# Layer-two gather loop on the GpSimd queue: a paced memset after each unit with its own buffer and semaphore, and a semaphore taken back from the table loads

A Trainium2 kernel in raw Bass, reviewed for correctness before it was run.

## The reference

~~~python
import numpy as np
import jax
import jax.numpy as jnp
def _softmax(x, axis=-1):
    return jax.nn.softmax(x, axis=axis)
def _gelu(x):
    return jax.nn.gelu(x, approximate=True)
def _silu(x):
    return jax.nn.silu(x)
def _sigmoid(x):
    return jax.nn.sigmoid(x)
def _layernorm(x, axis=-1, eps=1e-05):
    m = jnp.mean(x, axis=axis, keepdims=True)
    v = jnp.var(x, axis=axis, keepdims=True)
    return (x - m) / jnp.sqrt(v + eps)
def _scatter_add(tgt, idx, src, axis=0):
    return tgt.at[idx].add(src)
def _segment_sum(src, seg, n):
    return jax.ops.segment_sum(src, seg, n)
kernel_name = 'mk_gnn_preln_d2_gnn_r64_73597c'
def setup_inputs(seed: int=0):
    np.random.seed(seed)
    _w = jnp.asarray
    def _rec_inputs():
        import jax
        import jax.numpy as jnp
        _gk = jax.random.key(seed)
        x = -0.000202 + 1 * jax.random.normal(jax.random.fold_in(_gk, 1), (100000, 128), jnp.float32)
        src = jax.random.randint(jax.random.fold_in(_gk, 2), (50000,), 0, 100000, jnp.int32)
        dst = jax.random.randint(jax.random.fold_in(_gk, 3), (50000,), 0, 100000, jnp.int32)
        _o = jnp.argsort(dst, stable=True)
        src = src[_o]
        dst = dst[_o]
        edge_type_200 = jax.random.randint(jax.random.fold_in(_gk, 13), (50000,), 0, 200, jnp.int32)
        return (x, src, dst, edge_type_200)
    x, src, dst, edge_type_200 = _rec_inputs()
    def _L0_gnn_setup():
        import jax, jax.numpy as jnp
        import numpy as np
        N = 50000
        E = 500000
        R = 200
        DIN = 128
        DREL = 128
        DOUT = 128
        SLOPE = 0.01
        key = jax.random.key(seed)
        ks = jax.random.split(key, 6)
        x = jax.random.normal(ks[0], (N, DIN), dtype=jnp.float32)
        relation_embedding = jax.random.normal(ks[1], (R, DREL), dtype=jnp.float32)
        edge_index = jax.random.randint(ks[2], (2, E), 0, N, dtype=jnp.int32)
        edge_type = jax.random.randint(ks[3], (E,), 0, R, dtype=jnp.int32)
        W1 = jax.random.normal(ks[4], (2 * DIN + DREL, DOUT), dtype=jnp.float32) * 0.05
        b1 = jnp.zeros((DOUT,), dtype=jnp.float32)
        w2 = jax.random.normal(ks[5], (DOUT,), dtype=jnp.float32) * 0.05
        return {'x': x, 'relation_embedding': relation_embedding, 'W1': W1, 'b1': b1, 'w2': w2, 'edge_index': edge_index, 'edge_type': edge_type}
    _L0_gnn_all = _L0_gnn_setup()
    _L0_gnn_in = {k: v for k, v in _L0_gnn_all.items() if k in ('relation_embedding', 'W1', 'b1', 'w2')}
    del _L0_gnn_all
    def _L1_gnn_setup():
        import jax, jax.numpy as jnp
        import numpy as np
        N_NODES = 100000
        N_EDGES = 25000
        D_FEAT = 128
        key = jax.random.key(seed)
        k1, k2, k3 = jax.random.split(key, 3)
        feats = jax.random.normal(k1, (N_NODES, D_FEAT), dtype=jnp.float32)
        src = jax.random.randint(k2, (N_EDGES,), 0, N_NODES, dtype=jnp.int64)
        dst = jax.random.randint(k3, (N_EDGES,), 0, N_NODES, dtype=jnp.int64)
        return {'feats': feats, 'src': src, 'dst': dst}
    _L1_gnn_all = _L1_gnn_setup()
    _L1_gnn_in = {k: v for k, v in _L1_gnn_all.items() if k in ()}
    del _L1_gnn_all
    return {'x': x, 'src': src, 'dst': dst, 'edge_type_200': edge_type_200, 'L0_gnn_relation_embedding': _L0_gnn_in['relation_embedding'], 'L0_gnn_W1': _L0_gnn_in['W1'], 'L0_gnn_b1': _L0_gnn_in['b1'], 'L0_gnn_w2': _L0_gnn_in['w2']}
def reference(x, src, dst, edge_type_200, L0_gnn_relation_embedding, L0_gnn_W1, L0_gnn_b1, L0_gnn_w2):
    import jax
    import jax.numpy as jnp
    def _L0_gnn_ref(x, relation_embedding, W1, b1, w2, edge_index, edge_type):
        import jax, jax.numpy as jnp
        import numpy as np
        N = 50000
        E = 500000
        R = 200
        DIN = 128
        DREL = 128
        DOUT = 128
        SLOPE = 0.01
        src, dst = (edge_index[0], edge_index[1])
        n = x.shape[0]
        triple = jnp.concatenate([x[src], x[dst], relation_embedding[edge_type]], axis=1)
        c = triple @ W1 + b1
        b = jax.nn.leaky_relu(c @ w2, SLOPE)
        seg_max = jax.ops.segment_max(b, dst, num_segments=n)
        ex = jnp.exp(b - seg_max[dst])
        denom = jax.ops.segment_sum(ex, dst, num_segments=n)
        alpha = ex / denom[dst]
        out = jax.ops.segment_sum(c * alpha[:, None], dst, num_segments=n)
        return jax.nn.leaky_relu(out, SLOPE)
    def _L1_gnn_ref(feats, src, dst):
        import jax, jax.numpy as jnp
        import numpy as np
        N_NODES = 100000
        N_EDGES = 25000
        D_FEAT = 128
        n_nodes = feats.shape[0]
        msgs = feats[src]
        agg = jax.ops.segment_sum(msgs, dst, num_segments=n_nodes)
        deg = jax.ops.segment_sum(jnp.ones_like(dst, dtype=feats.dtype), dst, num_segments=n_nodes)
        out = jnp.where((deg > 0)[:, None], agg, feats)
        return out
    edge_index = jnp.stack([src, dst])
    h = jnp.maximum(_layernorm(x, axis=-1), 0.0)
    x = x + _L0_gnn_ref(h, L0_gnn_relation_embedding, L0_gnn_W1, L0_gnn_b1, L0_gnn_w2, edge_index, edge_type_200)
    h = jnp.maximum(_layernorm(x, axis=-1), 0.0)
    x = x + _L1_gnn_ref(h, src, dst)
    return x
_drawn_inputs = setup_inputs
def setup_inputs(seed=0):
    import zlib
    import numpy as np
    out = dict(_drawn_inputs(seed))
    spreads = {'L0_gnn_b1': (0.0, 0.1)}
    factors = {'L0_gnn_w2': 6.054}
    for name, (base, spread) in spreads.items():
        noise = np.random.default_rng([zlib.crc32(name.encode()), seed]).standard_normal(out[name].shape)
        drawn = base * np.exp(spread * noise) if base else spread * noise
        out[name] = jnp.asarray(drawn.astype(out[name].dtype))
    for name, factor in factors.items():
        out[name] = (out[name] * factor).astype(out[name].dtype)
    return out
~~~

## The kernel before

This version passed the check below.

Parts that the change does not touch are left out, as marked.

~~~python
import concourse.bass as bass
from concourse import mybir
from contextlib import ExitStack
P = 128
D = 128
GS = 16
BG = 4
NBLK = GS // BG
EPS = 1e-5
SLOPE = 0.01
FAR = float(2.0 ** 100)
SKIP = float(2 ** 20)
OFF = 200.0
def wait(engine, semaphore, value):
    if isinstance(value, int) and value <= 0:
        return
    engine.wait_ge(semaphore, value)
class Steps:
    def __init__(self, engine, semaphore, done):
        self.engine, self.semaphore, self.done = engine, semaphore, done
        self.n = 0
    def mark(self, instruction):
# ... lines 23 to 29 left out
def general_path(nc, ctx, sem, buffers, x, src_e, dst_e, typ_e, out):
    f32, i32, u32 = mybir.dt.float32, mybir.dt.int32, mybir.dt.uint32
    ALU, ACT, AX = mybir.AluOpType, mybir.ActivationFunctionType, mybir.AxisListType.X
    ident, w1a, w1s, ub, relw, R, te_p, c_p, y_p, xe, ae, sel, rows, tiny = buffers
    N, T = x.shape[0], dst_e.shape[1] // P
    NP = -(-N // (GS * P)) * GS * P
    C = D + 1
    full, rest = N // P, N % P
    def table(name, n, m):
        return nc.dram_tensor(name, (n, m), f32, kind="Internal").ap()
# ... lines 40 to 90 left out
    NORM = 9
# ... lines 92 to 95 left out
    def gather(into, a, at, n, moved):
        nc.gpsimd.indirect_dma_start(out=into, out_offset=None, in_=a,
                                     in_offset=bass.IndirectOffsetOnAxis(ap=at.bitcast(u32), axis=0),
                                     bounds_check=n, oob_is_err=False).then_inc(moved, 16)
    def scatter(a, at, from_, n, moved):
        nc.gpsimd.indirect_dma_start(out=a, out_offset=bass.IndirectOffsetOnAxis(ap=at.bitcast(u32), axis=0), in_=from_,
                                     in_offset=None, bounds_check=n, oob_is_err=False).then_inc(moved, 16)
    with nc.Block() as block:
# ... lines 104 to 128 left out
    with nc.Block() as block:
        walk, inner, moved = sem("g_messages"), sem("g_messages_dve"), sem("g_messages_moved")
        K, KD = 151, 2 * NORM + 8
        roots = Roots("g_messages", 2)
        @block.sync
        def _(sp):
            sp.sem_inc(walk, 1)
            with nc.sync.Fori(0, T) as t:
                sp.wait_ge(walk, K * t + 1)
# ... lines 138 to 141 left out
            sp.wait_ge(walk, K * T + 1)
        @block.gpsimd
        def _(pool):
            last_row, last_rel = nc.gpsimd.to_reg(N - 1), nc.gpsimd.to_reg(R - 1)
            with nc.gpsimd.Fori(0, T) as t:
                pool.wait_ge(walk, K * t + 49)
                pool.sem_inc(turned, 1)
                gather(x_src, x, src_i, last_row, moved)
                gather(x_dst, x, dst_i, last_row, moved)
                gather(gathered, relw_d, typ_i, last_rel, moved)
                gather(best0, max_d, dst_i, last_row, moved)
                pool.wait_ge(moved, 80 * t + 64)
                pool.sem_inc(walk, 64)
                pool.wait_ge(walk, K * t + 120)
                pool.sem_inc(turned, 1)
                scatter(max_d, dst_i, best, last_row, moved)
                pool.wait_ge(moved, 80 * t + 80)
                pool.sem_inc(walk, 16)
        @block.vector
        def _(dve):
# ... lines 162 to 199 left out
    with nc.Block() as block:
        walk, inner, moved = sem("g_sums"), sem("g_sums_dve"), sem("g_sums_moved")
        KS, KSD = 86, 5
        @block.sync
        def _(sp):
            sp.sem_inc(walk, 1)
            with nc.sync.Fori(0, T) as t:
                sp.wait_ge(walk, KS * t + 1)
                sp.dma_start(dst_i, tile_of(dst_e, t)).then_inc(walk, 16)
                sp.dma_start(cb, rows_of(c_d, t)).then_inc(walk, 16)
            sp.wait_ge(walk, KS * T + 1)
        @block.gpsimd
        def _(pool):
            last_row = nc.gpsimd.to_reg(N - 1)
            with nc.gpsimd.Fori(0, T) as t:
                pool.wait_ge(walk, KS * t + 33)
                pool.sem_inc(turned, 1)
                gather(best0, max_d, dst_i, last_row, moved)
                gather(gathered, sum_d, dst_i, last_row, moved)
                pool.wait_ge(moved, 48 * t + 32)
                pool.sem_inc(walk, 32)
                pool.wait_ge(walk, KS * t + 71)
                pool.sem_inc(turned, 1)
                scatter(sum_d, dst_i, joined, last_row, moved)
                pool.wait_ge(moved, 48 * t + 48)
                pool.sem_inc(walk, 16)
        @block.vector
        def _(dve):
# ... lines 228 to 254 left out
    def dense(name, a, sums, to, per, roots, arithmetic):
        walk, inner = sem(name), sem(name + "_dve")
        with nc.Block() as block:
            @block.sync
            def _(sp):
                def tile(t, n):
# ... lines 261 to 264 left out
                    sp.dma_start(rows_of(to, t, n), x_dst[0:n, :]).then_inc(walk, 16)
                sp.sem_inc(walk, 1)
                with nc.sync.Fori(0, full) as t:
                    tile(t, P)
                if rest:
                    tile(full, rest)
                sp.wait_ge(walk, 49 * (full + (rest > 0)) + 1)
            @block.vector
            def _(dve):
# ... lines 274 to 279 left out
                with nc.vector.Fori(0, full) as t:
                    tile(t)
                if rest:
                    tile(full)
            @block.scalar
            def _(act):
# ... lines 286 to 288 left out
                with nc.scalar.Fori(0, full) as t:
                    roots.scalar_turn(act, t)
                if rest:
                    roots.scalar_turn(act, full)
    def first_layer(chain, roots, t):
# ... lines 294 to 299 left out
    with nc.Block() as block:
        walk, inner, moved = sem("g_agg"), sem("g_agg_dve"), sem("g_agg_moved")
        KG, KGD = 85, NORM + 3
        roots = Roots("g_agg", 1)
        @block.sync
        def _(sp):
            sp.sem_inc(walk, 1)
            with nc.sync.Fori(0, T) as t:
                sp.wait_ge(walk, KG * t + 1)
                sp.dma_start(src_i, tile_of(src_e, t)).then_inc(walk, 16)
                sp.dma_start(dst_i, tile_of(dst_e, t)).then_inc(walk, 16)
            sp.wait_ge(walk, KG * T + 1)
        @block.gpsimd
        def _(pool):
            last_row = nc.gpsimd.to_reg(N - 1)
            with nc.gpsimd.Fori(0, T) as t:
                pool.wait_ge(walk, KG * t + 33)
                pool.sem_inc(turned, 1)
                gather(x_src, mid_d, src_i, last_row, moved)
                gather(gathered, agg_d, dst_i, last_row, moved)
                pool.wait_ge(moved, 48 * t + 32)
                pool.sem_inc(walk, 32)
                pool.wait_ge(walk, KG * t + 70)
                pool.sem_inc(turned, 1)
                scatter(agg_d, dst_i, joined, last_row, moved)
                pool.wait_ge(moved, 48 * t + 48)
                pool.sem_inc(walk, 16)
        @block.vector
        def _(dve):
# ... lines 329 to 359 left out
UN = 3
UE = 2
NODES = UN * P
SLOTS = UE * P
QU = 4
XS = 13
XPRE = 5
HALF = 196
NIN = 6
XE = 16
CR = 32
TB = 2
LB = 8
SB_ = 8
LAG = 15
FOREIGN = 400.0
UG = 8
UG2 = 2 * UG
SPANS = ((0, 2), (1, 3), (3, 3), (4, 4), (6, 4), (8, 4), (10, 3), (12, 3), (14, 2))
PT = len(SPANS)
UT = 5
# ... lines 381 to 383 left out
FIRST = (4, 2)
ROUNDS = -(-PT // 2)
UPPER = 64
T_COUNT, T_CHAIN, T_WINDOW, T_APART = 60, 110, 150, 22
# ... lines 388 to 395 left out
def gnn_two_layers(nc, x, src_e, dst_e, typ_e, rel, w1, b1, w2, out):
    f32, bf16, i32, u32 = mybir.dt.float32, mybir.dt.bfloat16, mybir.dt.int32, mybir.dt.uint32
    ALU, ACT, AX = mybir.AluOpType, mybir.ActivationFunctionType, mybir.AxisListType.X
    N = x.shape[0]
    W = dst_e.shape[1]
    EC = W // P
    R = rel.shape[0]
    RB = R - P
    RA = P - RB
    RC = 3 * RB - P
    C = D + 1
    NU = -(-N // NODES)
    NQ = -(-NU // QU)
    TC = 3
    TU = -(-NU // TC)
    assert TU * TC == NU and TU <= P and EC == 2 * HALF
    REST = N - (NU - 1) * NODES
    GROUPS = -(-N // P)
    NU2 = -(-GROUPS // UG)
    NP2 = NU2 // 2
    NG2 = NU2 * UG
    assert NU2 % 2 == 0 and XE2 % 2 == 0 and NP2 <= P and NG2 - 2 == GROUPS and NG2 - 2 == UN * NU - 1
    assert SPANS[UT - 1][0] < UG < SPANS[UT - 1][0] + SPANS[UT - 1][1] and SPANS[UT - 2][0] + SPANS[UT - 2][1] <= UG <= SPANS[UT][0]
    assert SPANS[PT - 1][0] >= UG2 - 2 and PT == 2 * UT - 1
    assert NU - (NQ - 1) * QU == 1 and P < REST < 2 * P
    tab_d = nc.dram_tensor("tab_d", (W, 3), f32, kind="Internal").ap()
    borders_d = nc.dram_tensor("borders_d", (NG2 + UG2, 1), f32, kind="Internal").ap()
    scan_d = nc.dram_tensor("scan_d", (NU * UE, 4 * P), f32, kind="Internal").ap()
    place_d = nc.dram_tensor("place_d", (NU, SLOTS), bf16, kind="Internal").ap()
    types_d = nc.dram_tensor("types_d", (NU, SLOTS), bf16, kind="Internal").ap()
    x1_d = nc.dram_tensor("x1_d", (N, D), f32, kind="Internal").ap()
    ctx = ExitStack()
    with ctx:
        def sb(name, shape, dt):
            return ctx.enter_context(nc.sbuf_tensor(name, shape, dt))
        def pb(name, shape, dt):
            return ctx.enter_context(nc.psum_tensor(name, shape, dt))
        def sem(name):
            return ctx.enter_context(nc.semaphore(name))
        ident = sb("ident", [P, P], f32)
        row = sb("row", [P, SLOTS], bf16)
        col = sb("col", [P, 2], f32)
        gbase = sb("gbase", [P, TC, UE], f32)
        ones = sb("ones", [P, 1], f32)
        w1s = sb("w1s", [P, 3, D], f32)
        w1a = sb("w1a", [P, C], f32)
        w1b = sb("w1b", [P, C], f32)
        ub = sb("ub", [P, 1], f32)
        relw = sb("relw", [P, 2, C], f32)
        relk = sb("relk", [P, 5, C], bf16)
        kcol = sb("kcol", [P, 3], f32)
        general = sb("general", [P, 1], i32)
        general2 = sb("general2", [P, 1], i32)
        idx2 = sb("idx2", [P, PT * NP2], u32)
        plc2 = sb("plc2", [P, PT * NP2], f32)
        small2 = sb("small2", [P, 67], f32)
        borders = small2[0:TU, 0:9].rearrange("p (k i) -> p k i", i=UN)
        counts = small2[0:TU, 9:15].rearrange("p (k i) -> p k i", i=2)
        rows2 = UPPER + NP2
        ends2, from2, wrong2 = small2[0:rows2, 15:32], small2[0:rows2, 32:42], small2[0:rows2, 42:52]
        minus2, width2, at2 = small2[0:rows2, 52:57], small2[0:rows2, 57:62], small2[0:rows2, 62:67].bitcast(i32)
        spare1 = sb("spare1", [P, 3 * P], f32)
        spare2 = sb("spare2", [P, 3 * P], f32)
        places1 = spare1[0:TU, :].bitcast(bf16).rearrange("p (k s) -> p k s", s=SLOTS)
        less = spare2[0:TU, :].bitcast(bf16).rearrange("p (k s) -> p k s", s=SLOTS)
        win2 = spare1[0:rows2, :].rearrange("p (c t) -> p c t", t=3)
        pl2, skip2, idf2 = (spare2[0:rows2, k * P:(k + 1) * P] for k in range(3))
        idx_t = sb("idx_t", [P, UE * NU], u32)
        plc_t = sb("plc_t", [P, UE * NU], f32)
        none_t = sb("none_t", [P, UN * NU], f32)
        xn = sb("xn", [P, XS, QU * UN, D], f32)
        xe = sb("xe", [P, XE, UE, D], f32)
        an = sb("an", [P, 2, UN, D], f32)
        ae = sb("ae", [P, 2, UE, D], f32)
        th = sb("th", [P, 2, 2 * SLOTS], f32)
        row2 = th[:, 0, 0:4 * P]
        selT = sb("selT", [P, 4, UE, 2, P], f32)
        ot = sb("ot", [P, 2, 3, QU * SLOTS], bf16)
        plr = sb("plr", [P, TB, QU * SLOTS], bf16)
        tyr = sb("tyr", [P, TB, QU * SLOTS], bf16)
        cs = sb("cs", [P, CR, UE, D + 2], f32)
        sel = sb("sel", [P, 4, UE, 2 * P], f32)
        lr = sb("lr", [P, 4, UN, D + 2], f32)
        scn = sb("scn", [SB_ * UE, 2, 4, P], f32)
        soft = sb("soft", [SB_ * UE, 6, P], f32)
        sc = sb("sc", [P, SB_ * UE], f32)
        rc = sb("rc", [P, SB_ * UE], f32)
        alpha = sb("alpha", [P, 2, SB_ * UE], f32)
        LC = max(LB * (UN + UE), LB2 * (UG + UT + 1))
        st = sb("st", [P, 2, LC, 3], f32)
        tiny = sb("tiny", [P, 2, LC], f32)
        rstd0 = sb("rstd0", [P, LC], f32)
# ... lines 488 to 569 left out
        with ExitStack() as ctx1:
            block = ctx1.enter_context(nc.Block())
            @block.sync
            def _(sp):
# ... lines 574 to 595 left out
                sp.dma_start(types_d.rearrange("(k p) s -> p k s", p=TU), tyb).then_inc(k_out, 16)
            @block.gpsimd
            def _(pool):
                g = nc.gpsimd
                steps = Steps(pool, k_pool, 0)
                g.iota(gbase[:, :, :], pattern=[[UN * TU, TC], [1, UE]], base=0, channel_multiplier=UN, allow_small_or_imprecise_dtypes=True)
# ... lines 602 to 732 left out
                steps.then(v.tensor_tensor(pl[:, :, 1, :], gwin[:, :, 1, :, 0], base[:, :, 1:2].to_broadcast([TU, TC, P + 1]), ALU.subtract))
                steps.then(v.tensor_scalar(fo[:, :, 1, :], pl[:, :, 1, :], float(SLOTS), None, ALU.is_ge))
                rows_of(1)
                v.tensor_scalar(over[:, 0, :], pl[:, :, 1, 0], 0.0, None, ALU.is_lt)
                steps.then(v.tensor_scalar(over[:, 1, :], pl[:, :, 1, P], float(SLOTS), None, ALU.is_lt))
                v.tensor_reduce(bad[0:TU, 1:2], over.rearrange("p j k -> p (j k)"), AX, ALU.add).then_inc(k_bad, 1)
                dve.wait_ge(k_idxT, UE)
                v.tensor_copy(idx_t[:, TU:2 * TU], c_p[:, 0, TU:2 * TU]).then_inc(k_idxc, 1)
                tables_of(1)
                v.tensor_copy(idx_t[:, 2 * TU:TC * TU], c_p[:, 0, 2 * TU:TC * TU])
                v.tensor_copy(idx_t[:, TC * TU:2 * TC * TU], c_p[:, 1, 0:TC * TU])
                dve.wait_ge(k_flag, 1)
                steps.then(v.tensor_scalar(badf, flag_p, 0.5, None, ALU.is_gt))
                v.tensor_copy(general2[0:1, 0:1], badf)
                v.tensor_copy(general[0:1, 0:1], badf).then_inc(k_ready, 1)
                dve.wait_ge(k_ready, 2)
        xe_g = part(4 * GS * D, start=0).rearrange("p (a b c) -> p a b c", a=4, c=D)
        ae_g, sel_g = (part(8 * D).rearrange("p (a b c) -> p a b c", a=2, c=D) for _ in range(2))
        rows_g = part(8 * P).rearrange("p (a b) -> p a b", b=P)
        tiny_g = part(12 * 2 * GS).rearrange("p (a b) -> p a b", b=2 * GS)
        general_buffers = (ident, w1a, w1s, ub, relw, R, t_p, c_p, y_p, xe_g, ae_g, sel_g, rows_g, tiny_g)
        flag = nc.values_load(general[0:1, 0:1], min_val=0, max_val=1, skip_runtime_bounds_check_because="the chip makes it 0 or 1")
        with nc.If(flag == 0), ExitStack() as ctx2:
            class Layer:
                def __init__(self, n):
                    self.n = n
                    self.ahead = 2
                    self.dve = sem(f"dve_{n}")
                    self.var = sem(f"var_{n}")
                    self.ln = sem(f"ln_{n}")
                    self.rstd0 = sem(f"rstd0_{n}")
                    self.rstd = sem(f"rstd_{n}")
                    self.nrm = sem(f"nrm_{n}")
                    self.sel = sem(f"sel_{n}")
                    self.y = sem(f"y_{n}")
                    self.x1 = sem(f"x1_{n}")
            L1, L2 = Layer(1), Layer(2)
            turns, s_own = sem("turns"), sem("own")
            stored = Ring(sem, "stored", XS2, 32)
            tables_in = Ring(sem, "tables_in", TB, 32)
            scn_in = Ring(sem, "scn_in", 2, 16)
            s_turn, s_ev, s_selT, s_oh, s_c, s_cs, s_lr = (sem(name) for name in ("turn", "ev", "selT", "oh", "c", "cs", "lr"))
            s_b, s_bT, s_d, s_w, s_sB, s_wT, s_al, s_soft = (sem(name) for name in ("b", "bT", "d", "w", "sB", "wT", "al", "soft"))
            def cut(sizes, most, total=NU):
                at, found = 0, []
                while at < total:
                    n = min(sizes[len(found)] if len(found) < len(sizes) else most, total - at)
                    found.append((at, at + n))
                    at += n
                return found
            def by_unit(batches):
                return {u: j for j, (lo, hi) in enumerate(batches) for u in range(lo, hi)}
            LNB, SMB = cut((2, 2, 4, 4, 4, 4) + 29 * (LB,) + (4, 2, 2, 1), LB), cut((), SB_)
            LN_OF, SM_OF = by_unit(LNB), by_unit(SMB)
            LNB2 = cut((1, 1, 2) + 44 * (LB2,) + 6 * (1,), LB2, NU2)
            LN2_OF = by_unit(LNB2)
            SM_END = {hi - 1: k for k, (lo, hi) in enumerate(SMB)}
            PAIRS = -(-NU // 2)
            def statistics_steps(batches, ahead):
                units, ends = {}, {}
                done = None
                for j, (lo, hi) in enumerate(batches):
                    end = lo - ahead - 2
                    if done is None:
                        done = end - (hi - lo)
                    for i, u in enumerate(range(lo, hi)):
                        units.setdefault(min(done + 1 + i * (end - done) // (hi - lo), end), []).append(u)
                    ends[end] = j
                    done = end
                return units, ends
            for L, batches in ((L1, LNB), (L2, LNB2)):
                L.batches = batches
                L.units_at, L.batch_end = statistics_steps(batches, L.ahead)
                L.first_step = min(L.units_at)
            def column(u, e):
# ... lines 808 to 824 left out
            def tiles2(u):
                return UT - u % 2 - (u == NU2 - 1)
            def spans2(u):
                first = u % 2 * UG
                found = []
                for k in range(u % 2 * (UT - 1), u % 2 * (UT - 1) + UT - (u == NU2 - 1)):
                    lo, hi = max(SPANS[k][0], first), min(SPANS[k][0] + SPANS[k][1], first + UG)
                    found.append((k, lo - first, hi - lo, lo - SPANS[k][0]))
                return found
            def landed2(u):
                first_layer = 16 * UE * len(range(u % XE2, NU, XE))
                return first_layer + 16 * ((UT - u % 2) * (u // XE2) + tiles2(u))
            def valid2(u):
                return 0 <= u < NU2
            block = ctx2.enter_context(nc.Block())
            @block.sync
            def _(sp):
                def load_x(q):
                    if q >= XS:
                        sp.wait_ge(stored.of(q - XS), stored.count(q - XS))
                    for rows_, g0, g1, np_ in parts_of(x, q):
                        sp.dma_start(xn[0:np_, q % XS, g0:g1, :], rows_).then_inc(x_in.of(q), 16)
                def load_x2(q):
                    at, per = UG * P * q, QU * NODES
                    for n in range(at // per, (min(at + UG * P, N) - 1) // per + 1):
                        sp.wait_ge(stored.of(n), stored.count(n))
                    if q < XS2:
                        for n in range(NQ - XS + UG * q // (QU * UN), NQ - XS + (UG * q + UG - 1) // (QU * UN) + 1):
                            sp.wait_ge(stored.of(n), stored.count(n))
                    else:
                        sp.wait_ge(stored.of(NQ + q - XS2), stored.count(NQ + q - XS2))
                    for rows_, g0, g1, np_ in parts2_of(x1_d, q):
                        sp.dma_start(xs2_of(q)[0:np_, g0:g1, :], rows_).then_inc(x_in.of(NQ + q), 16)
                def load_tables(q):
                    wait(sp, s_selT, QU // 2 * (q - TB + 1))
                    wait(sp, s_oh, q - TB + 1)
                    lo, hi = QU * q, min(QU * (q + 1), NU)
                    sp.sem_inc(turns, 1)
                    for to, table in ((plr, place_d), (tyr, types_d)):
                        sp.dma_start(to[:, q % TB, 0:(hi - lo) * SLOTS],
                                     table[lo:hi, :].rearrange("g s -> (g s)").partition_broadcast(P)
                                     ).then_inc(tables_in.of(q), 16)
                def load_scan(k):
                    lo, hi = SMB[k]
                    wait(sp, s_al, k - 1)
                    sp.dma_start(scn[0:UE * (hi - lo), k % 2, :, :].rearrange("g a b -> g (a b)"), scan_d[UE * lo:UE * hi, :]).then_inc(scn_in.of(k), 16)
                def store(q):
                    sp.wait_ge(L1.x1, min(QU // 2 * (q + 1), PAIRS))
                    for rows_, g0, g1, np_ in parts_of(x1_d, q):
                        sp.dma_start(rows_, xn[0:np_, q % XS, g0:g1, :]).then_inc(stored.of(q), 16)
                def store2(q):
                    sp.wait_ge(L2.x1, q + 1)
                    for rows_, g0, g1, np_ in parts2_of(out, q):
                        sp.dma_start(rows_, xs2_of(q)[0:np_, g0:g1, :]).then_inc(stored.of(NQ + q), 16)
                def load_ends2():
                    by = borders_d.rearrange("(r j) o -> r (j o)", j=UG2)
                    for at in (0, UPPER):
                        last = at + NP2 - 1
                        sp.dma_start(ends2[at:last, 0:UG2], by[0:NP2 - 1, :]).then_inc(k_moved2, 16)
                        sp.dma_start(ends2[at:last, UG2:UG2 + 1], by[1:NP2, 0:1], allow_slow_non_contiguous=True).then_inc(k_moved2, 16)
                        sp.dma_start(ends2[last:last + 1, 0:UG2 - 1], by[NP2 - 1:NP2, 0:UG2 - 1]).then_inc(k_moved2, 16)
                        for c in (UG2 - 1, UG2):
                            sp.dma_start(ends2[last:last + 1, c:c + 1], by[NP2 - 1:NP2, UG2 - 2:UG2 - 1]).then_inc(k_moved2, 16)
                sp.wait_ge(k_out, 32)
                for q in range(2):
                    load_tables(q)
                sp.wait_ge(k_relx, 1)
                sp.dma_start(relk[RB:P, 3, :], relx[0:RA, 0, :]).then_inc(k_relk, 16)
                sp.dma_start(relk[0:RB - RA, 4, :], relx[RA:RB, 0, :]).then_inc(k_relk, 16)
                sp.dma_start(relk[RB - RA:RC, 4, :], relx[0:RB, 1, :]).then_inc(k_relk, 16)
                for q in range(2, XPRE):
                    load_x(q)
                sp.wait_ge(k_scan, 1)
                sp.dma_start(scan_d.rearrange("(k p e) c -> p k (e c)", p=TU, e=UE),
                             mt.rearrange("p (k e) a s -> p k (e a s)", e=UE)).then_inc(k_out, 16)
# ... lines 900 to 916 left out
                        sp.dma_start(places1, place_d.rearrange("(k p) s -> p k s", p=TU)).then_inc(k_moved2, 16)
                    if t == T_COUNT // QU + 6:
                        sp.wait_ge(k_borders, 1)
                        sp.dma_start(borders_d[0:UN * NU, :].rearrange("(k p i) o -> p k (i o)", p=TU, i=UN), borders[:, :, :]
                                     ).then_inc(k_moved2, 16)
                    if t == T_COUNT // QU + 10:
                        sp.wait_ge(k_moved2, 32)
                        load_ends2()
                behind = 2
                for t in range(NU2 + behind):
                    if t + early < NU2:
                        load_x2(t + early)
                    if t >= behind:
                        store2(t - behind)
                for n in range(NQ + NU2 - XS2, NQ + NU2):
                    sp.wait_ge(stored.of(n), stored.count(n))
            @block.gpsimd
            def _(pool):
                last_row = nc.gpsimd.to_reg(N - 1)
                def gather(u):
                    wait(pool, L1.nrm, u - XE + 1)
                    for e in range(UE):
                        if u < FIRST[e]:
                            continue
                        j = column(u, e)
                        nc.gpsimd.indirect_dma_start(out=xe_of(u)[:, e, :], out_offset=None, in_=x,
                                                     in_offset=bass.IndirectOffsetOnAxis(ap=idx_t[:, j:j + 1], axis=0),
                                                     bounds_check=last_row, oob_is_err=False
                                                     ).then_inc(gathered.of(u), 16)
                def gather2(u):
                    wait(pool, L2.y, u - XE2 + 1)
                    for k in range(tiles2(u)):
                        j = NP2 * (u % 2 * UT + k) + u // 2
                        nc.gpsimd.indirect_dma_start(out=xe2_of(u)[:, k, :], out_offset=None, in_=x1_d,
                                                     in_offset=bass.IndirectOffsetOnAxis(ap=idx2[:, j:j + 1], axis=0),
                                                     bounds_check=last_row, oob_is_err=False
                                                     ).then_inc(gathered.sems[u % XE2], 16)
                def window2(k):
                    if k == 0:
                        pool.wait_ge(k_borders, 2)
                    else:
                        pool.wait_ge(k_rows2, k)
                    nc.gpsimd.indirect_dma_start(out=win2.rearrange("p c t -> p (c t)"), out_offset=None, in_=tab_d,
                                                 in_offset=bass.IndirectOffsetOnAxis(ap=at2[:, k:k + 1].bitcast(u32), axis=0)
                                                 ).then_inc(k_win2, 16)
                for u in range(NU):
                    if (u - T_WINDOW) % T_APART == 0 and 0 <= (u - T_WINDOW) // T_APART < ROUNDS:
                        window2((u - T_WINDOW) // T_APART)
                    gather(u)
                pool.wait_ge(s_c, NU)
                nc.gpsimd.iota(row2, pattern=[[1, 4 * P]], base=0, channel_multiplier=0, allow_small_or_imprecise_dtypes=True
                               ).then_inc(k_row2, 1)
                for n in range(NQ - XS, NQ):
                    pool.wait_ge(stored.of(n), stored.count(n))
                pool.wait_ge(L1.nrm, NU)
                pool.wait_ge(k_tables2, ROUNDS)
                for u in range(NU2):
                    gather2(u)
            spare = cs[:, :, :, :].rearrange("p a b c -> p (a b c)")
            WIDE = max(sum(n for k, g, n, c in spans2(u)) for u in (0, 1)) * P
            own2_ = spare[:, 0:3 * UG * D].rearrange("p (u g d) -> p u g d", u=3, d=D)
            edge2 = spare[:, 3 * UG * D:3 * (UG + UT - 1) * D].rearrange("p (u e d) -> p u e d", u=3, d=D)
            sel2 = spare[:, 3 * (UG + UT - 1) * D:3 * (UG + UT - 1) * D + 2 * WIDE].rearrange("p (u s) -> p u s", u=2)
            sel2_third = sel[:, :, :, :].rearrange("p a e s -> p (a e s)")[:, 0:WIDE]
            shared2 = an[:, 0, 0:2, :]
            def sel2_of(u):
                return sel2[:, u % 3, :] if u % 3 < 2 else sel2_third
            sums2 = [y_p, c_p, t_p]
            @block.vector
            def _(dve):
                v = nc.vector
                def rel_parts():
                    for c, n, to in ((0, P, [relk[:, i, :] for i in range(3)]),
                                     (1, RB, [relk[0:RB, 3, :], relx[0:RB, 0, :], relx[0:RB, 1, :]])):
                        sm.then(v.tensor_copy(to[0], relw[0:n, c, :]))
                        sm.then(v.tensor_tensor(junk[0:n, :], relw[0:n, c, :], to[0], ALU.subtract))
                        sm.then(v.tensor_copy(to[1], junk[0:n, :]))
                        last = v.tensor_tensor(to[2], junk[0:n, :], to[1], ALU.subtract)
                        if c == 0:
                            sm.then(last)
                    last.then_inc(k_relx, 1)
                def scan_masks():
                    q = pq.rearrange("p k (e c) -> p (k e) c", c=P)
                    v.memset(mt[:, :, 2, 0:1], 0.0)
                    v.memset(mt[:, :, 3, P - 1:P], 0.0)
                    v.tensor_tensor(mt[:, :, 2, 1:P], q[:, :, 1:P], q[:, :, 0:P - 1], ALU.is_equal)
                    sm.then(v.tensor_tensor(mt[:, :, 3, 0:P - 1], q[:, :, 0:P - 1], q[:, :, 1:P], ALU.is_equal))
                    v.tensor_scalar(mt[:, :, 0:2, :], mt[:, :, 2:4, :], 1.0, FAR, ALU.subtract, ALU.mult).then_inc(k_scan, 1)
                def stats(s):
                    for u in L1.units_at.get(s, ()):
                        j = LN_OF[u]
                        n = u // QU
                        if u % QU == 0:
                            dve.wait_ge(x_in.of(n), x_in.count(n))
                        dve.wait_ge(gathered.of(u), gathered.count(u))
                        at = u - LNB[j][0]
# ... lines 1013 to 1040 left out
                def variances(L, s):
# ... lines 1042 to 1044 left out
                    ln.settle()
                    wait(dve, L.rstd, j)
                    v.tensor_scalar(var[:, :], st[:, j % 2, :, 2], 1.0 / D, EPS, ALU.mult, ALU.add).then_inc(L.var, 1)
                def ln_piece(L, s, piece):
# ... lines 1049 to 1073 left out
                def softmax_piece(s, piece):
# ... lines 1075 to 1081 left out
                    if piece == 0:
                        dve.wait_ge(s_cs, hi)
                        wait(dve, s_bT, k)
                        b = cs[:, lo % CR:lo % CR + hi - lo, :, D]
                        v.scalar_tensor_tensor(sc[:, 0:n].rearrange("p (u e) -> p u e", e=UE), b, SLOPE, b, ALU.mult, ALU.max).then_inc(s_b, 1)
# ... lines 1087 to 1093 left out
                    if piece == 3:
                        sm.settle()
                        wait(dve, s_w, k)
                        v.tensor_tensor(d[0:n, :], s_p[0:n, 0:P], mB[0:n, :], ALU.subtract).then_inc(s_d, 1)
                    if piece == 4:
                        dve.wait_ge(s_w, k + 1)
                        sm.mark(v.tensor_tensor_scan(sF[0:n, :], reset[:, 2, :], w[0:n, :], 0.0, ALU.mult, ALU.add))
                    if piece == 5:
                        sm.settle()
                        wait(dve, s_wT, k)
                        v.tensor_tensor_scan(sB[0:n, ::-1], reset[:, 3, ::-1], sF[0:n, ::-1], 0.0, ALU.mult, ALU.max).then_inc(s_sB, 1)
                    if piece == 6:
# ... lines 1106 to 1109 left out
                def places(i):
# ... lines 1111 to 1113 left out
                    if 2 * i % QU == 0:
                        dve.wait_ge(tables_in.of(q), tables_in.count(q))
                    wait(dve, s_turn, 2 * i - 2)
                    at = 2 * i % QU * SLOTS
                    p = plr[:, q % TB, at:at + n * SLOTS].rearrange("p (b s) -> p b s", s=P)
# ... lines 1119 to 1122 left out
                def kinds(q):
                    if not 0 <= q < NQ:
                        return
                    dve.wait_ge(tables_in.of(q), tables_in.count(q))
                    wait(dve, s_c, QU * (q - 1))
                    n = min(QU, NU - QU * q) * SLOTS
                    for i in range(3):
                        last = v.tensor_scalar(ot[:, q % 2, i, 0:n], tyr[:, q % TB, 0:n], kcol[:, i:i + 1], None, ALU.is_equal)
                    last.then_inc(s_oh, 1)
                def select(u):
                    if not valid(u):
                        return
                    wait(dve, L1.y, u - 3)
                    k = SM_OF[u]
                    if u == SMB[k][0]:
# ... lines 1138 to 1144 left out
                def select2(u):
                    if not valid2(u):
                        return
                    wait(dve, L2.y, u - 2)
                    at, to = 0, sel2_of(u)
                    for k, first, n, c in spans2(u):
# ... lines 1151 to 1234 left out
                def slope1(i):
# ... lines 1236 to 1240 left out
                    y = lr[:, at:at + n, :, :].rearrange("p u i c -> p (u i) c")[:, :, 0:D]
                    v.scalar_tensor_tensor(y, y, SLOPE, y, ALU.mult, ALU.max).then_inc(s_own, 1)
                def add1(i):
                    if not 0 <= i < PAIRS:
# ... lines 1245 to 1248 left out
                    v.tensor_scalar(none_t[:, 2 * UN * i:2 * UN * i + UN * n], y[:, :, D + 1], 0.5, None, ALU.is_lt)
                    dve.wait_ge(s_own, i + 1)
                    v.tensor_tensor(xs, xs, y[:, :, 0:D], ALU.add).then_inc(L1.x1, 1)
                def add2(u):
# ... lines 1253 to 1304 left out
            def _(act):
# ... lines 1306 to 1311 left out
                def norm(u):
# ... lines 1313 to 1317 left out
                    at = u - LNB[j][0]
                    wait(act, s_turn, u - 1)
                    for i in range(UN):
                        c = UN * at + i
# ... lines 1322 to 1327 left out
                def norm2(u):
# ... lines 1329 to 1333 left out
                    at = u - LNB2[j][0]
                    wait(act, L2.y, u - 2)
                    for g in range(groups2(u)):
                        c = UG * at + g
                        a(own2_[:, u % 3, g, :], xs2_of(u)[:, g, :], ACT.Relu, bias=nbias[:, j % 2, c:c + 1], scale=rstd[:, j % 2, c:c + 1])
                    wait(act, L2.x1, u - 2)
                    for e in range(tiles2(u)):
                        c = LB2 * UG + (UT + 1) * at + (e if e < UT - 1 else UT)
# ... lines 1342 to 1359 left out
                def exponentials(k):
                    n = UE * (SMB[k][1] - SMB[k][0])
                    act.wait_ge(s_d, k + 1)
                    wait(act, s_wT, k)
                    a(soft[0:n, 3, :], soft[0:n, 2, :], ACT.Exp).then_inc(s_w, 1)
                nc.scalar.preload_act_table_set("natural_log_exp_and_others")
# ... lines 1366 to 1379 left out
            def _(pe):
# ... lines 1381 to 1410 left out
                def aggregate(u):
# ... lines 1412 to 1414 left out
                    if not valid(u + LAG + 1):
                        wait(pe, s_lr, u - 1)
                    width, y, one = D + 2, y_p[:, u % 2, :], sel[:, u % 4, :, :]
                    of = [cs[:, u % CR, e, :] for e in range(UE)]
# ... lines 1419 to 1449 left out
                def scores_to_rows(k):
                    n = UE * (SMB[k][1] - SMB[k][0])
                    pe.wait_ge(s_b, k + 1)
                    wait(pe, s_d, k)
                    tr(s_p[0:n, 0:P], sc[:, 0:n], ident[:, :]).then_inc(s_bT, 1)
                def weights_to_columns(k):
                    n = UE * (SMB[k][1] - SMB[k][0])
                    pe.wait_ge(s_sB, k + 1)
                    wait(pe, s_al, k)
                    for c, a in enumerate((soft[:, 3, :], soft[:, 5, :])):
                        last = tr(s_p[:, P + n * c:P + n * (c + 1)], a[0:n, :], ident[0:n, 0:n])
# ... lines 1461 to 1486 left out
        with nc.If(flag2 == 0):
            with nc.Block() as block:
                @block.sync
                def _(sp):
                    sp.wait_ge(k_ready, 1)
                @block.gpsimd
                def _(pool):
                    pool.wait_ge(k_ready, 1)
# ... lines 1495 to 1505 left out
def kernel(x, src, dst, edge_type_200, L0_gnn_relation_embedding, L0_gnn_W1, L0_gnn_b1, L0_gnn_w2):
# ... lines 1507 to 1517 left out
    args = [nc.dram_tensor(f"in_{k}", a.shape, mybir.dt.from_np(a.dtype), kind="ExternalInput").ap() for k, a in arrays.items()]
    out = nc.dram_tensor("out", x.shape, mybir.dt.float32, kind="ExternalOutput").ap()
# ... lines 1520 to 1523 left out
~~~

## The change

The change puts a short GpSimd instruction after each layer-two unit's gathers, so that the Pool queue does not issue the next unit's descriptors immediately. `pause` clears a small private buffer, `rest`. Each clear waits for the previous one through `k_rest`, so the writes to `rest` stay in order. The semaphore comes from `turns`, which the table loads only incremented, so the number of semaphores stays the same.

~~~diff
--- before.py
+++ after.py
@@ -446,8 +446,9 @@
         kcol = sb("kcol", [P, 3], f32)
         general = sb("general", [P, 1], i32)
         general2 = sb("general2", [P, 1], i32)
         idx2 = sb("idx2", [P, PT * NP2], u32)
+        rest = sb("rest", [P, 72], f32)
         plc2 = sb("plc2", [P, PT * NP2], f32)
         small2 = sb("small2", [P, 67], f32)
         borders = small2[0:TU, 0:9].rearrange("p (k i) -> p k i", i=UN)
         counts = small2[0:TU, 9:15].rearrange("p (k i) -> p k i", i=2)
@@ -766,9 +767,9 @@
                     self.sel = sem(f"sel_{n}")
                     self.y = sem(f"y_{n}")
                     self.x1 = sem(f"x1_{n}")
             L1, L2 = Layer(1), Layer(2)
-            turns, s_own = sem("turns"), sem("own")
+            k_rest, s_own = sem("rest"), sem("own")
             stored = Ring(sem, "stored", XS2, 32)
             tables_in = Ring(sem, "tables_in", TB, 32)
             scn_in = Ring(sem, "scn_in", 2, 16)
             s_turn, s_ev, s_selT, s_oh, s_c, s_cs, s_lr = (sem(name) for name in ("turn", "ev", "selT", "oh", "c", "cs", "lr"))
@@ -858,9 +859,8 @@
                 def load_tables(q):
                     wait(sp, s_selT, QU // 2 * (q - TB + 1))
                     wait(sp, s_oh, q - TB + 1)
                     lo, hi = QU * q, min(QU * (q + 1), NU)
-                    sp.sem_inc(turns, 1)
                     for to, table in ((plr, place_d), (tyr, types_d)):
                         sp.dma_start(to[:, q % TB, 0:(hi - lo) * SLOTS],
                                      table[lo:hi, :].rearrange("g s -> (g s)").partition_broadcast(P)
                                      ).then_inc(tables_in.of(q), 16)
@@ -950,8 +950,11 @@
                         nc.gpsimd.indirect_dma_start(out=xe2_of(u)[:, k, :], out_offset=None, in_=x1_d,
                                                      in_offset=bass.IndirectOffsetOnAxis(ap=idx2[:, j:j + 1], axis=0),
                                                      bounds_check=last_row, oob_is_err=False
                                                      ).then_inc(gathered.sems[u % XE2], 16)
+                def pause(n):
+                    wait(pool, k_rest, n)
+                    nc.gpsimd.memset(rest[:, :], 0.0).then_inc(k_rest, 1)
                 def window2(k):
                     if k == 0:
                         pool.wait_ge(k_borders, 2)
                     else:
@@ -971,8 +974,9 @@
                 pool.wait_ge(L1.nrm, NU)
                 pool.wait_ge(k_tables2, ROUNDS)
                 for u in range(NU2):
                     gather2(u)
+                    pause(u)
             spare = cs[:, :, :, :].rearrange("p a b c -> p (a b c)")
             WIDE = max(sum(n for k, g, n, c in spans2(u)) for u in (0, 1)) * P
             own2_ = spare[:, 0:3 * UG * D].rearrange("p (u g d) -> p u g d", u=3, d=D)
             edge2 = spare[:, 3 * UG * D:3 * (UG + UT - 1) * D].rearrange("p (u e d) -> p u e d", u=3, d=D)
~~~

## The check

The check is the build for the chip, then a run in the instruction-level simulator with its race detector on. The run must end, and the outputs must be finite and agree with the reference within bounds. The ways it can end:

A. it passes
B. a data race: two accesses to the same memory (SBUF, PSUM or DRAM) that nothing orders, a PSUM bank conflict among them
C. a semaphore race: a wait that different increments can meet, or an increment or clear that is not ordered with a wait and can change what the wait sees
D. deadlock or hang: instructions wait on each other for ever, whether the build finds the cycle, the simulator stops, or the run times out
E. NaN or inf turns up in an output or on the way
F. wrong values: finite, but they differ from the reference by more than the check allows
G. a read of memory that was never written or still holds another tile's data, or an access out of bounds
H. the build refuses the kernel: no space, an operand or instruction that the hardware rules do not allow, or a check of the builder such as low-precision accumulation
I. the chip stops the program with an error

## The review, before the run

**SBUF space (least trust).** `rest = sb("rest", [P, 72], f32)` adds 288 bytes per partition.
- From the declarations, N = 100000 gives NU = 261, GROUPS = 782, NU2 = 98 and NP2 = 49. The `cut((1, 1, 2) + 44 * (LB2,) + 6 * (1,))` schedule suggests LB2 = 2, so LC = 40.
- The large tensors are `xn` 79872, `cs` 33280, `xe` 16384, `ot` 12288, `selT` 8192, `sel` 8192 and `lr` 6240 bytes.
- The visible tensors, `rest` excluded, total about 210870 bytes. The unseen `rstd`, `nbias` and `var` probably add about 800. With `rest` the total is near 211960.
- The Trainium skill's page on SBUF gives about 208 KiB usable, which is 212992 bytes. About 1000 bytes remain. Padding every tensor to 32 bytes would take about 400 of them.
- It fits unless the omitted declarations take several hundred bytes more. The total is close enough to the limit that this cannot be fully closed.
- 288 is a multiple of 32, so the tensors behind it keep their alignment under the `bitcast` views.

**The buffer `rest`.** Its only accessor is `nc.gpsimd.memset(rest[:, :], 0.0)`. It has its own allocation and no alias, and nothing reads it. Successive writes are ordered by `wait(pool, k_rest, n)`. An fp32 memset of SBUF on GpSimd is legal and touches no PSUM.

**Counts on `k_rest`.**
- For u = 0, `wait` returns at once because the value is 0. The memset then raises the semaphore to 1.
- For u = n, the wait needs n, which is exactly the number of earlier memsets. The memset then raises it to n + 1. The last wait is for 97 and the final value is 98.
- Increment n + 1 cannot happen before wait n has passed, so no wait can be met by a different increment. No other engine touches the semaphore.

**Deadlock.** `pause(u)` depends only on earlier Pool instructions, so it adds no edge from another engine. `gather2(u)` still waits for `L2.y` at `u - XE2 + 1`, as before. The Pool engine is later by one short instruction per unit. Consumers wait on the gather semaphores, whose counts are unchanged because `pause` does not touch `gathered`.

**Removal of `sp.sem_inc(turns, 1)`.** No visible line waits on `turns`, so the increment supplied no ordering to another engine. The question is whether it made the waits before it effective for the two DMAs.
- `load_tables` keeps `wait(sp, s_selT, QU // 2 * (q - TB + 1))`, which covers `plr`, and `wait(sp, s_oh, q - TB + 1)`, which covers `tyr`. Both come before both DMAs on the SP queue.
- For q = 0 and 1 both waits are skipped. `sp.wait_ge(k_out, 32)` already orders the reads of `place_d` and `types_d`.
- The same shape passed elsewhere without an increment. `load_x2` issues several waits and then DMAs. `load_ends2` follows a single wait with ten DMAs. `load_x` follows one wait with a loop of DMAs.
- The `tables_in` ring stays ordered. The second use of a slot follows `s_oh`, which `kinds` raises after its own wait on `tables_in`.
- A hidden use of `turns` would fail the build with a name error. A semaphore that is incremented in one place and never visibly waited on makes this unlikely.

**Names.** `rest` in `general_path` is a local of another function, and `REST` is a different name. A semaphore and a tensor may share a name, as `selT` already does.

**Semaphore budget.** One is removed and one added at the same place, so the count is unchanged.

**Layer-two data.** Indices, `bounds_check`, the destinations `xe2_of(u)[:, k, :]` and the waits for `stored` and `k_tables2` are untouched. No arithmetic changes, so values match the passing version. There is no new read of unwritten memory, and no PSUM bank is involved.

**Port sharing.** GpSimd and VectorE share SBUF ports, so the memset may block or be blocked for a while. That costs time and does not affect results.

Chances: A 87%, B 3%, C 1%, D 1%, E 0.5%, F 1%, G 0.5%, H 5.5%, I 0.5%.

Forecast: A.

## The result

The version passed the check.

## An earlier try

An earlier version of this change failed with a data race:

~~~text
RaceCondition: Single-core race (core 0)
WRITE(rest) without proper synchronization with prior op WRITE(rest) which is Pool instruction #561, but this WRITE is only synchronized with Pool instructions through #33.
Prior Instruction I-2695 :  PL Memset out=[dt.float32@rest_set:[[72, 128], [1, 72]]] mode=Const constant=0 
Current Instruction I-2700 :  PL Memset out=[dt.float32@rest_set:[[72, 128], [1, 72]]] mode=Const constant=0 
~~~

From that version to this one:

~~~diff
--- before.py
+++ after.py
@@ -762,19 +762,19 @@
                     self.var = sem(f"var_{n}")
                     self.ln = sem(f"ln_{n}")
                     self.rstd0 = sem(f"rstd0_{n}")
                     self.rstd = sem(f"rstd_{n}")
                     self.nrm = sem(f"nrm_{n}")
                     self.sel = sem(f"sel_{n}")
                     self.y = sem(f"y_{n}")
                     self.x1 = sem(f"x1_{n}")
             L1, L2 = Layer(1), Layer(2)
-            turns, s_own = sem("turns"), sem("own")
+            k_rest, s_own = sem("rest"), sem("own")
             stored = Ring(sem, "stored", XS2, 32)
             tables_in = Ring(sem, "tables_in", TB, 32)
             scn_in = Ring(sem, "scn_in", 2, 16)
             s_turn, s_ev, s_selT, s_oh, s_c, s_cs, s_lr = (sem(name) for name in ("turn", "ev", "selT", "oh", "c", "cs", "lr"))
             s_b, s_bT, s_d, s_w, s_sB, s_wT, s_al, s_soft = (sem(name) for name in ("b", "bT", "d", "w", "sB", "wT", "al", "soft"))
             def cut(sizes, most, total=NU):
                 at, found = 0, []
                 while at < total:
                     n = min(sizes[len(found)] if len(found) < len(sizes) else most, total - at)
@@ -854,19 +854,18 @@
                             sp.wait_ge(stored.of(n), stored.count(n))
                     else:
                         sp.wait_ge(stored.of(NQ + q - XS2), stored.count(NQ + q - XS2))
                     for rows_, g0, g1, np_ in parts2_of(x1_d, q):
                         sp.dma_start(xs2_of(q)[0:np_, g0:g1, :], rows_).then_inc(x_in.of(NQ + q), 16)
                 def load_tables(q):
                     wait(sp, s_selT, QU // 2 * (q - TB + 1))
                     wait(sp, s_oh, q - TB + 1)
                     lo, hi = QU * q, min(QU * (q + 1), NU)
-                    sp.sem_inc(turns, 1)
                     for to, table in ((plr, place_d), (tyr, types_d)):
                         sp.dma_start(to[:, q % TB, 0:(hi - lo) * SLOTS],
                                      table[lo:hi, :].rearrange("g s -> (g s)").partition_broadcast(P)
                                      ).then_inc(tables_in.of(q), 16)
                 def load_scan(k):
                     lo, hi = SMB[k]
                     wait(sp, s_al, k - 1)
                     sp.dma_start(scn[0:UE * (hi - lo), k % 2, :, :].rearrange("g a b -> g (a b)"), scan_d[UE * lo:UE * hi, :]).then_inc(scn_in.of(k), 16)
                 def store(q):
@@ -946,18 +945,21 @@
                                                      ).then_inc(gathered.of(u), 16)
                 def gather2(u):
                     wait(pool, L2.y, u - XE2 + 1)
                     for k in range(tiles2(u)):
                         j = NP2 * (u % 2 * UT + k) + u // 2
                         nc.gpsimd.indirect_dma_start(out=xe2_of(u)[:, k, :], out_offset=None, in_=x1_d,
                                                      in_offset=bass.IndirectOffsetOnAxis(ap=idx2[:, j:j + 1], axis=0),
                                                      bounds_check=last_row, oob_is_err=False
                                                      ).then_inc(gathered.sems[u % XE2], 16)
+                def pause(n):
+                    wait(pool, k_rest, n)
+                    nc.gpsimd.memset(rest[:, :], 0.0).then_inc(k_rest, 1)
                 def window2(k):
                     if k == 0:
                         pool.wait_ge(k_borders, 2)
                     else:
                         pool.wait_ge(k_rows2, k)
                     nc.gpsimd.indirect_dma_start(out=win2.rearrange("p c t -> p (c t)"), out_offset=None, in_=tab_d,
                                                  in_offset=bass.IndirectOffsetOnAxis(ap=at2[:, k:k + 1].bitcast(u32), axis=0)
                                                  ).then_inc(k_win2, 16)
                 for u in range(NU):
@@ -967,19 +969,19 @@
                 pool.wait_ge(s_c, NU)
                 nc.gpsimd.iota(row2, pattern=[[1, 4 * P]], base=0, channel_multiplier=0, allow_small_or_imprecise_dtypes=True
                                ).then_inc(k_row2, 1)
                 for n in range(NQ - XS, NQ):
                     pool.wait_ge(stored.of(n), stored.count(n))
                 pool.wait_ge(L1.nrm, NU)
                 pool.wait_ge(k_tables2, ROUNDS)
                 for u in range(NU2):
                     gather2(u)
-                    nc.gpsimd.memset(rest[:, :], 0.0)
+                    pause(u)
             spare = cs[:, :, :, :].rearrange("p a b c -> p (a b c)")
             WIDE = max(sum(n for k, g, n, c in spans2(u)) for u in (0, 1)) * P
             own2_ = spare[:, 0:3 * UG * D].rearrange("p (u g d) -> p u g d", u=3, d=D)
             edge2 = spare[:, 3 * UG * D:3 * (UG + UT - 1) * D].rearrange("p (u e d) -> p u e d", u=3, d=D)
             sel2 = spare[:, 3 * (UG + UT - 1) * D:3 * (UG + UT - 1) * D + 2 * WIDE].rearrange("p (u s) -> p u s", u=2)
             sel2_third = sel[:, :, :, :].rearrange("p a e s -> p (a e s)")[:, 0:WIDE]
             shared2 = an[:, 0, 0:2, :]
             def sel2_of(u):
                 return sel2[:, u % 3, :] if u % 3 < 2 else sel2_third
~~~

## Why

The riskiest place is the buffer `rest`, because one Pool instruction writes it again after every unit and nothing else touches it. The earlier try had a bare `nc.gpsimd.memset(rest[:, :], 0.0)` after `gather2(u)`. It failed with `WRITE(rest) without proper synchronization with prior op WRITE(rest)`.

The cause can be read from that line. The memset carried no `then_inc`, so no semaphore reported its completion and no wait could name it. The message states the same gap: the prior write is Pool instruction #561, and the later one is only synchronized with Pool instructions through #33. Both writes stood on one engine in program order, and the detector did not accept that as an order between them.

This version closes the gap in `pause`. The memset ends in `.then_inc(k_rest, 1)`, and the next call begins with `wait(pool, k_rest, n)`. With the 98 units of the review's count, call n finds n earlier memsets. The wait for n is therefore met only when all of them are complete.

Call 0 skips its wait, because the helper returns for `value <= 0`. The last wait is for 97 and the semaphore ends at 98. Memset n+1 is issued only after its own wait, so no later increment can meet an earlier wait.

Small slips on either side would break this (not run). A wait for n - 1 would cover the memsets only up to n - 2 and leave the pair of the earlier try unordered. A wait for n + 1 would stand before the memset that supplies the last increment, on the same queue, so Pool would wait for itself.

The loop adds no circular wait. `pause(u)` waits only for Pool's own earlier memset. The gathers keep their increments on `gathered.sems[u % XE2]` and their wait on `L2.y`, so consumers see the same counts as before.

The second place is the semaphore taken from `turns`. In the code shown it was only incremented, in `load_tables`. The two waits on `s_selT` and `s_oh` remain ahead of both DMAs on the SP queue and guard the reuse of `plr` and `tyr`. A slip here would have been to drop one of those waits together with the increment, which could leave a table load unordered with the readers of its slot (not run). The pass shows that the build and the race detector accept the loads without the increment.

The third place is space. `rest` costs 288 bytes per partition. The earlier try already held this tensor, with 72 columns in the message, and it reached the simulator. The pass confirms that the buffer fits.

Values cannot change through `rest`, since nothing shown reads it and no index or arithmetic line was touched.

The evidence leaves some things open. The step from the earlier try to this version changes two things at once, the `pause` handshake and the removal of `turns`. The message ties the failure to `rest`, and only the handshake touches `rest`. Why `turns` was incremented at all is not shown. Whether `k_rest` could have been added while keeping `turns` was not run. No timing is shown, so it is open whether the pause spaces the gathers usefully.

The race report also does not show that a chip would have produced a wrong result. The Trainium skill's GPSIMD Engine Reference says that each Q7 core serves its own 16 partitions and that consecutive Pool instructions are no barrier between different cores. Both memsets write zero to the same bytes.

## On a chip

The pass says nothing about time: the Trainium skill's SBUF page says GpSimd shares a port pair with VectorE and is shut out while a 2-port VectorE instruction holds it, so the cost of the memset and its wait in each unit has to be measured. Whether the spacing helps the gathers on a chip rests on nothing shown.

## The review in hindsight

The forecast was right. The deciding step was to look for completion order between the writes, not just program order: "Successive writes are ordered by `wait(pool, k_rest, n)`". The count that follows it, from no wait at u = 0 to a wait for 97 and a final value of 98, closed both the race and the self-wait. The earlier try failed at exactly the point where that handshake was missing.

The treatment of `turns` was also sound. It asked what the removed increment could have been ordering, then pointed to the waits that stay in `load_tables` and to loads of the same shape that already passed without an increment.

The place given least trust, SBUF space, rested partly on a guess: "The unseen `rstd`, `nbias` and `var` probably add about 800". The review said that the total could not be fully closed and gave a build refusal of any kind 5.5%, which is fair for declarations left out. The real risk of this change lay in the repeated write to `rest`, and there the review went straight to the line that orders it.

## What to carry to other kernels

When a loop writes one scratch buffer again on the same engine, give each write an increment and make the next write wait for it. Program order alone failed the race check here, even for a buffer that nobody reads. Count the first trip and the last: call n may wait for n completions, and no more, when its own increment comes after the wait. When a semaphore is taken from other code, check that no line waits on it and that the waits beside its increment stay.
